# A change to a kernel

A Trainium2 kernel in raw Bass. Each change is traced through the code before it is run; then its result is given, and at the end why.

## The inputs

From the reference program:

~~~python
kernel_name = 'mk_gnn_ffn_d1_gnn_r8_b2bea6'
~~~

The reference program's inputs, by name, type and shape:

~~~text
x: float32 [1250, 512]
src: int32 [20000]
dst: int32 [20000]
edge_attr_64: float32 [20000, 64]
L0_gnn_W1: float32 [1088, 512]
L0_gnn_b1: float32 [512]
L0_gnn_W2: float32 [512, 512]
L0_gnn_b2: float32 [512]
L0_gnn_W3: float32 [1024, 512]
L0_gnn_b3: float32 [512]
L0_gnn_W4: float32 [512, 512]
L0_gnn_b4: float32 [512]
L0_gnn_gamma: float32 [512]
L0_gnn_beta: float32 [512]
L0_ffn_gate_weight: float32 [16, 512]
L0_ffn_w1: float32 [16, 256, 512]
L0_ffn_w2: float32 [16, 512, 256]
~~~

## The kernel

This version passes the check below. Parts that the changes do not touch are left out, as marked.

~~~python
from contextlib import ExitStack
import concourse.bass as bass
from concourse import mybir
F32 = mybir.dt.float32
F32R = mybir.dt.float32r
I32 = mybir.dt.int32
ALU = mybir.AluOpType
ACT = mybir.ActivationFunctionType
AX_X = mybir.AxisListType.X
NODES, HID, EDGES, EDIM = 1250, 512, 20000, 64
EXPERTS, FFN = 16, 256
P = 128
# ... lines 13 to 18 left out
TILES = (EDGES + BLOCKS * (P - 1)) // P
PAIRS = TILES // 2
# ... lines 21 to 25 left out
assert TILES % 2 == 0 and PAIRS % 2 == 1
# ... lines 27 to 37 left out
def f32(ap):
    return ap.bitcast(F32)
def need(eng, sem, n):
    if not isinstance(n, int) or n > 0:
        eng.wait_ge(sem, n)
def item(i, c):
    return i * 2 + c, c % 2, i + c // 2
def within(n, count):
    return not isinstance(n, int) or 0 <= n < count
def steps(eng, step, first, last, lo, hi):
    for s in range(first, lo):
# ... lines 49 to 54 left out
def gnn_ffn_kernel(nc, x, src, dst, edge_attr, W1, b1, W2, b2, W3, b3, W4, b4, gamma, beta, gate_w, w1, w2, out):
    top = ExitStack()
    with top:
# ... lines 58 to 61 left out
        ea_scr = dram("ea_scr", (EDGES + P, EDIM), F32)
        idx_scr = dram("idx_scr", (EDGES + P, 3), I32)
        mask_scr = dram("mask_scr", (EXPERTS, BLOCKS * NE), F32)
        def sb(name, shape, dt, ctx=top):
            return ctx.enter_context(nc.sbuf_tensor(name, shape, dt))
# ... lines 67 to 82 left out
        block_off = sb("block_off", [P, TILES], F32, edge_ctx)
        iota_n = sb("iota_n", [P, NE], F32, edge_ctx)
# ... lines 85 to 92 left out
def prologue(nc, T):
# ... lines 94 to 98 left out
    start_i, block_i, block_off, iota_n = T["start_i"], T["block_i"], T["block_off"], T["iota_n"]
# ... lines 100 to 102 left out
    with ctx:
        def sb(name, shape, dt):
            return ctx.enter_context(nc.sbuf_tensor(name, shape, dt))
        def pb(name, shape, dt=F32):
            return ctx.enter_context(nc.psum_tensor(name, shape, dt))
# ... lines 108 to 132 left out
        tail_ea = sb("tail_ea", [P, EDIM], F32)
# ... lines 134 to 136 left out
        first = sb("first", [P, BLOCKS + 2], F32)
# ... lines 138 to 150 left out
        carrier = sb("carrier", [1, 2], F32)
        ea_row = sb("ea_row", [EP, EDIM], F32)
# ... lines 153 to 158 left out
        names = ("w1_in w2_in wc_in bias_in dst_in src_in next_in rec_out tail_out ea_out next_set const pool_step dve_step "
                 "w1_hi w1_lo edge_hi bias_hi_ready bias_ready cnt_ready cnt_sum var_ready rstd_ready xn_ready op_zero op_ready "
                 "xt_tr xT_hi xT_lo a_ready b_ready a_out b_out meta_ready rank_step pos_ready scat_in scat_out row_ready carried").split()
        S = {n: sem(n) for n in names}
# ... lines 163 to 169 left out
        def _(sp):
# ... lines 171 to 182 left out
            for k in range(2):
                sp.dma_start(wc_raw[k * EDIM:(k + 1) * EDIM, :], W1[2 * HID:2 * HID + EDIM, :]).then_inc(S["wc_in"], 16)
            sp.wait_ge(S["xn_ready"], BLOCKS)
            sp.dma_start(w2_raw, W2.rearrange("(k p) n -> p k n", p=P)).then_inc(S["w2_in"], 16)
            def step(i, c):
                t, k, _ = item(i, c - 1)
                if within(t, BLOCKS):
                    sp.wait_ge(S["a_out"], t + 1)
                    sp.dma_start(src_rows[bass.ds(t, 1)].rearrange("a p d -> (a p) d"), tabs[:, k, 0, :]).then_inc(a_stored[k], 16)
                    sp.wait_ge(S["b_out"], t + 1)
                    sp.dma_start(dst_rows[bass.ds(t, 1)].rearrange("a p d -> (a p) d"), tabs[:, k, 1, :]).then_inc(b_stored[k], 16)
# ... lines 194 to 198 left out
        def _(pool):
# ... lines 200 to 208 left out
            c.inc(nc.gpsimd.iota(iota_n[:], [[1, NE]], base=0, channel_multiplier=0, allow_small_or_imprecise_dtypes=True))
# ... lines 210 to 227 left out
            def step(i, c):
                t, k, _ = item(i, c)
                if within(t, BLOCKS):
                    pool.wait_ge(S["xn_ready"], t + 1)
                    need(pool, S["xt_tr"], t - 1)
                    nc.gpsimd.tensor_copy(xn_op[0:NB, k, :], xn_all[:, bass.ds(t, 1), :].rearrange("p a d -> p (a d)")).then_inc(S["op_ready"], 1)
# ... lines 234 to 239 left out
            nc.gpsimd.memset(carrier[:], 0.0).then_inc(S["carried"], 1)
            with pool.If(unsorted > 0):
                pool.wait_ge(S["pos_ready"], 1)
                ea_cols = edge_attr.rearrange("(p j) d -> j p d", p=EP)
                with pool.Fori(0, EJ) as j:
                    pool.dma_start(ea_row[:], ea_cols[bass.ds(j, 1)].rearrange("a p d -> (a p) d")).then_inc(S["scat_in"], 16)
                    nc.gpsimd.tensor_copy(rec_row[:], rec_i[:, bass.ds(j, 1), :].rearrange("p a r -> p (a r)")).then_inc(S["row_ready"], 1)
                    nc.gpsimd.tensor_copy(pos_row[:], pos_i[:, bass.ds(j, 1)]).then_inc(S["row_ready"], 1)
# ... lines 248 to 250 left out
                    nc.gpsimd.tensor_tensor(carrier[0:1, 0:1], carrier[0:1, 1:2], carrier[0:1, 1:2], ALU.add).then_inc(S["carried"], 1)
                    pool.indirect_dma_start(out=ea_scr[:, :], out_offset=bass.IndirectOffsetOnAxis(ap=pos_row[:, 0:1], axis=0),
                                            in_=ea_row[:], in_offset=None).then_inc(S["scat_out"], 16)
                    pool.indirect_dma_start(out=idx_scr[:, :], out_offset=bass.IndirectOffsetOnAxis(ap=pos_row[:, 0:1], axis=0),
# ... lines 255 to 264 left out
        def _(act):
# ... lines 266 to 276 left out
            def step(i, c):
# ... lines 278 to 282 left out
                t, k, used = item(i, c - 1)
                if within(t, BLOCKS):
                    act.wait_ge(S["a_ready"], t + 1)
                    need(act, a_stored[k], used * 16)
# ... lines 287 to 293 left out
        def _(dve):
# ... lines 295 to 313 left out
            c.step(nc.vector.tensor_tensor(rs[:, 2, :], rs[:, 1, :], rs[:, 1, :], ALU.mult))
            c.step(nc.vector.scalar_tensor_tensor(out=rs[:, 3, :], in0=mv[:, :, 1], scalar=EPS, in1=rs[:, 2, :], op0=ALU.add, op1=ALU.mult))
            c.step(nc.vector.tensor_scalar(rs[:, 3, :], rs[:, 3, :], -0.5, 1.5, ALU.mult, ALU.add))
            c.step(nc.vector.tensor_tensor(rs[:, 2, :], rs[:, 1, :], rs[:, 3, :], ALU.mult))
            for t in range(BLOCKS):
                nc.vector.tensor_scalar(xn_all[:, t, :], x_raw[0:NB, t, :], mv[:, t, 0:1], rs[:, 2, t:t + 1], ALU.subtract, ALU.mult).then_inc(S["xn_ready"], 1)
            for k in range(2 * KC):
                dve.wait_ge(S["w1_hi"], k + 1)
                nc.vector.tensor_tensor(w1l[:, k, :], w1_raw[:, k, :], f32(w1h[:, k, :]), ALU.subtract).then_inc(S["w1_lo"], 1)
# ... lines 323 to 325 left out
            c.inc(nc.vector.tensor_scalar(minus_r[:], ones[0:2, :], -1.0, None, ALU.mult))
            c.step(nc.vector.tensor_tensor(bias_raw[:], bias_raw[:], f32(bias_hi[:]), ALU.subtract))
            c.step(nc.vector.tensor_scalar(bias_raw[:], bias_raw[:], row_is1[0:2, 1:2], None, ALU.mult))
            nc.vector.scalar_tensor_tensor(out=bias_r[:], in0=f32(bias_hi[:]), scalar=row_is1[0:2, 0:1], in1=bias_raw[:],
                                           op0=ALU.mult, op1=ALU.add).then_inc(S["bias_ready"], 1)
            dve.wait_ge(S["cnt_sum"], 1)
            c.inc(nc.vector.tensor_copy(first[:], ps_m[:, 0:BLOCKS + 2]))
            c.step(nc.vector.tensor_copy(row_off[:], ps_m[0:EP, 64:64 + BLOCKS + 2]))
            nc.vector.tensor_copy(flag_i[:], first[0:1, BLOCKS + 1:BLOCKS + 2]).then_inc(S["meta_ready"], 1)
            c.step(nc.vector.scalar_tensor_tensor(out=cnt_i[:], in0=first[:, 1:BLOCKS + 1], scalar=float(P - 1), in1=first[:, 0:BLOCKS],
                                                  op0=ALU.add, op1=ALU.subtract))
            c.step(nc.vector.tensor_scalar(cnt_i[:], cnt_i[:], 7, None, ALU.arith_shift_right))
            c.step(nc.vector.tensor_copy(nt[:], cnt_i[:]))
            c.step(nc.vector.tensor_tensor_scan(out=tbase[:, 1:BLOCKS + 1], data0=ones[:, 0:BLOCKS], data1=nt[:], initial=0.0,
                                                op0=ALU.mult, op1=ALU.add))
            c.step(nc.vector.scalar_tensor_tensor(out=off[:], in0=tbase[:], scalar=-float(P), in1=first[:, 0:BLOCKS + 1],
                                                  op0=ALU.mult, op1=ALU.add))
            c.inc(nc.vector.tensor_tensor(doff[:], off[:, 1:BLOCKS + 1], off[:, 0:BLOCKS], ALU.subtract))
# ... lines 344 to 347 left out
            for b in range(BLOCKS):
                c.inc(nc.vector.tensor_scalar(reached[:, b, :], reached[:, b, :], doff[:, b:b + 1], None, ALU.mult))
            c.wait()
            c.step(nc.vector.tensor_reduce(out=start_f[:], in_=reached[:].rearrange("p b t -> p t b"), axis=AX_X, op=ALU.add))
            c.step(nc.vector.scalar_tensor_tensor(out=start_f[:], in0=iota_t[:], scalar=float(P), in1=start_f[:], op0=ALU.mult, op1=ALU.add))
            c.inc(nc.vector.tensor_scalar(start_i[:], start_f[:], float(EDGES), None, ALU.min))
            c.inc(nc.vector.tensor_copy(block_i[:], block_f[:]))
            c.inc(nc.vector.tensor_scalar(block_off[:], block_f[:], float(NB), None, ALU.mult))
            c.wait()
            unsorted = dve.value_load(flag_i[0:1, 0:1], min_val=0, max_val=EDGES)
            with dve.If(unsorted > 0):
                for b in range(BLOCKS + 1):
                    ins = nc.vector.tensor_tensor_scan(out=rank[:, b, :], data0=below[:, BLOCKS, :], data1=below[:, b, :],
                                                       initial=row_off[:, b:b + 1], op0=ALU.mult, op1=ALU.add)
                ins.then_inc(S["rank_step"], 1)
                dve.wait_ge(S["rank_step"], 1)
                nc.vector.tensor_tensor(rank[:, 0:BLOCKS, :], rank[:, 1:BLOCKS + 1, :], rank[:, 0:BLOCKS, :], ALU.subtract).then_inc(S["rank_step"], 1)
                nc.vector.tensor_tensor(below[:, 0:BLOCKS, :], below[:, 1:BLOCKS + 1, :], below[:, 0:BLOCKS, :], ALU.subtract).then_inc(S["rank_step"], 1)
                dve.wait_ge(S["rank_step"], 3)
                for b in range(BLOCKS):
                    ins = nc.vector.tensor_scalar(rank[:, b, :], rank[:, b, :], first[0:EP, b:b + 1], -1.0, ALU.add, ALU.add)
                ins.then_inc(S["rank_step"], 1)
                dve.wait_ge(S["rank_step"], 4)
                nc.vector.tensor_tensor(rank[:, 0:BLOCKS, :], rank[:, 0:BLOCKS, :], below[:, 0:BLOCKS, :], ALU.mult).then_inc(S["rank_step"], 1)
                dve.wait_ge(S["rank_step"], 5)
                nc.vector.tensor_reduce(out=pos_f[:], in_=rank[:, 0:BLOCKS, :].rearrange("p b j -> p j b"), axis=AX_X, op=ALU.add).then_inc(S["rank_step"], 1)
                dve.wait_ge(S["rank_step"], 6)
                nc.vector.tensor_copy(pos_i[:], pos_f[:]).then_inc(S["pos_ready"], 1)
            def step(i, c):
                t, k, _ = item(i, c)
                if within(t, BLOCKS):
                    dve.wait_ge(S["xT_hi"], t + 1)
                    nc.vector.tensor_tensor(xTl[:, k, :], ps_t[:, k, 0:KC * NE], f32(xTh[:, k, :]), ALU.subtract).then_inc(S["xT_lo"], 1)
                t, k, used = item(i, c - 1)
                if within(t, BLOCKS):
                    dve.wait_ge(S["b_ready"], t + 1)
                    need(dve, b_stored[k], used * 16)
                    nc.vector.tensor_copy(tabs[:, k, 1, :], ps_b[0:NB, k, :]).then_inc(S["b_out"], 1)
            steps(dve, step, 0, BLOCKS, 4, BLOCKS - 1)
            dve.wait_ge(S["edge_hi"], 2)
            nc.vector.tensor_tensor(W2l[:], w2_raw, f32(W2h[:]), ALU.subtract).then_inc(S["dve_step"], 1)
            nc.vector.tensor_tensor(Wcl[:], wc_raw[:], f32(Wch[:]), ALU.subtract).then_inc(S["dve_step"], 1)
        @block.tensor
        def _(pe):
            pe.wait_ge(S["const"], 1)
            pe.wait_ge(S["cnt_ready"], 1)
            nc.tensor.matmul(ps_m[:, 0:BLOCKS + 2], ones[0:EP, :], row_cnt[:], start=True, stop=True)
            nc.tensor.matmul(ps_m[0:EP, 64:64 + BLOCKS + 2], tri[:], row_cnt[:], start=True, stop=True).then_inc(S["cnt_sum"], 1)
            pe.wait_ge(S["w1_lo"], 2 * KC)
            pe.wait_ge(S["bias_ready"], 1)
            def step(i, c):
                t, k, _ = item(i, c)
                if within(t, BLOCKS):
                    pe.wait_ge(S["op_ready"], t + 1)
                    need(pe, S["xT_lo"], t - 1)
                    for q in range(KC):
                        ins = nc.tensor.transpose(ps_t[:, k, q * NE:(q + 1) * NE], xn_op[:, k, q * P:(q + 1) * P], ident[0:NE, 0:NE])
                    ins.then_inc(S["xt_tr"], 1)
                t, k, _ = item(i, c - 1)
                if within(t, BLOCKS):
                    pe.wait_ge(S["xT_lo"], t + 1)
                    for n, ps, ready, free in ((0, ps_a, "a_ready", "a_out"), (1, ps_b, "b_ready", "b_out")):
                        o = ps[0:NE, k, :]
                        need(pe, S[free], t - 1)
                        if n == 1:
                            nc.tensor.matmul(o, plus_r[:, 0:NE], bias_r[:, 0, :], start=True, stop=False)
                        for q in range(KC):
                            hi, lo = xTh[:, k, q * NE:(q + 1) * NE], xTl[:, k, q * NE:(q + 1) * NE]
                            nc.tensor.matmul(o, hi, w1h[:, n * KC + q, :], start=(q == 0 and n == 0), stop=False)
                            nc.tensor.matmul(o, hi, w1l[:, n * KC + q, :], start=False, stop=False)
                            ins = nc.tensor.matmul(o, lo, w1h[:, n * KC + q, :], start=False, stop=(q == KC - 1))
                        ins.then_inc(S[ready], 1)
            steps(pe, step, 0, BLOCKS, 4, BLOCKS - 1)
    nc.clear_and_free_semaphores(sems)
    nc.all_engine_barrier()
def edge_phase(nc, T):
    W2h, W2l, Wch, Wcl = T["W2h"], T["W2l"], T["Wch"], T["Wcl"]
    ident, minus_r, bias_r, half_col, iota_n = T["ident"], T["minus_r"], T["bias_r"], T["half_col"], T["iota_n"]
    start_i, block_i, block_off, agg = T["start_i"], T["block_i"], T["block_off"], T["agg"]
    src_table, dst_table, ea_scr, idx_scr = T["src_table"], T["dst_table"], T["ea_scr"], T["idx_scr"]
    ctx, sems = ExitStack(), []
    with ctx:
        def sb(name, shape, dt=F32):
            return ctx.enter_context(nc.sbuf_tensor(name, shape, dt))
        def sem(name):
            sems.append(nc.alloc_semaphore(name))
            return sems[-1]
        idx_sl = sb("idx_sl", [P, 2, 2, 3], I32)
        ea_sl = sb("ea_sl", [P, 2, 2, EDIM])
        ea_hl = sb("ea_hl", [P, 2, 2, 2 * EDIM], F32R)
        eaT = sb("eaT", [2 * EDIM, 2, 2, P], F32R)
        gath = sb("gath", [P, 2, 2, HID])
        pre = sb("pre", [P, 2, 2, HID])
        act1 = sb("act1", [P, 2, 2, HID])
        act2 = sb("act2", [P, 2, 2, HID])
        hTh = sb("hTh", [P, 2, 2, HID], F32R)
        hTl = sb("hTl", [P, 2, 2, HID], F32R)
# ... lines 445 to 451 stand in the diff
        ps_2 = ctx.enter_context(nc.psum_tensor("ps_2", [P, 2, 2, HID], F32))
# ... lines 453 to 460 stand in the diff
        @block.sync
        def _(sp):
            def step(i, c):
                q, k, used = item(i, c + 4)
# ... lines 465 to 470 stand in the diff
                        sp.dma_start(ea_sl[:, k, j, :], ea_scr[bass.ds(first, P), :]).then_inc(ea_in[k], 16)
            steps(sp, step, FIRST, LAST, LO, HI)
        @block.gpsimd
# ... lines 474 to 479 stand in the diff
            def step(i, c):
                b, kb, used = item(i, c + 2)
                if within(b, PAIRS):
                    pool.wait_ge(src_gath[kb], used * 32 + 32)
                    carry(b, 1, S["dst_free"])
                    for j in range(2):
# ... lines 486 to 491 stand in the diff
                    need(pool, S["sum_ps"], q - 1)
                    nc.gpsimd.tensor_tensor(msg_lo[:, k], act2[:, k], f32(msg_hi[:, k]), ALU.subtract).then_inc(S["msg_lo_ready"], 1)
                g, kg, used = item(i, c + 3)
                if within(g, PAIRS):
                    pool.wait_ge(idx_in[kg], used * 32 + 32)
                    need(pool, S["pre_ready"], g - 1)
                    carry(g, 0, S["src_free"])
                    for j in range(2):
                        pool.indirect_dma_start(out=gath[:, kg, j, :], out_offset=None, in_=src_table[:, :],
                                                in_offset=bass.IndirectOffsetOnAxis(ap=idx_sl[:, kg, j, 0:1], axis=0)).then_inc(src_gath[kg], 16)
            steps(pool, step, FIRST, LAST, LO, HI)
        @block.scalar
        def _(act):
            nc.scalar.preload_act_table_set(EXP_LN_SET)
            def step(i, c):
                q, k, _ = item(i, c)
                first = within(q, PAIRS)
                q2, k2, _ = item(i, c - 2)
                second = within(q2, PAIRS)
                if second:
# ... lines 512 to 525 stand in the diff
                if first:
                    act.wait_ge(S["sq1"], q + 1)
                    nc.scalar.activation(act1[:, k], act1[:, k], ACT.Ln, bias=half_col[:], scale=0.5).then_inc(S["ln1"], 1)
                if second:
                    act.wait_ge(S["sq2"], q2 + 1)
                    nc.scalar.activation(act2[:, k2], act2[:, k2], ACT.Ln, bias=half_col[:], scale=0.5).then_inc(S["ln2"], 1)
                if first:
                    act.wait_ge(S["ln1"], q + 1)
                    nc.scalar.activation(act1[:, k], act1[:, k], ACT.Exp, scale=-1.0).then_inc(S["quot1"], 1)
                if second:
                    act.wait_ge(S["ln2"], q2 + 1)
                    nc.scalar.activation(act2[:, k2], act2[:, k2], ACT.Exp, scale=-1.0).then_inc(S["quot2"], 1)
                n, kn, _ = item(i, c + 1)
                if within(n, PAIRS):
                    act.wait_ge(S["pre_ready"], n + 1)
                    need(act, S["hT_ps"], n - 1)
                    nc.scalar.activation(act1[:, kn], pre[:, kn], ACT.Exp).then_inc(S["exp1"], 1)
            steps(act, step, FIRST, LAST, LO, HI)
        @block.vector
        def _(dve):
            def step(i, c):
                q, k, _ = item(i, c)
# ... lines 548 to 553 stand in the diff
                    nc.vector.tensor_copy(eaT[:, kn], ps_1[:, :, 0:P]).then_inc(S["eaT_ready"], 1)
# ... lines 555 to 565 stand in the diff
                if within(n, PAIRS):
                    dve.wait_ge(S["lin1_ps"], n + 1)
                    dve.wait_ge(both_gath[kn], used * 32 + 32)
                    need(dve, S["h_ready"], n - 1)
                    nc.vector.tensor_tensor(pre[:, kn], ps_1[:], gath[:, kn], ALU.add).then_inc(S["pre_ready"], 1)
                a, ka, _ = item(i, c - 4)
                if within(a, PAIRS):
                    rows = []
                    for j in range(2):
                        b = dve.value_load(block_i[0:1, bass.ds(a * 2 + j, 1)], min_val=0, max_val=BLOCKS - 1)
                        rows.append(agg[:, bass.ds(b, 1), :].rearrange("p a d -> p (a d)"))
                r, kr, _ = item(i, c - 1)
# ... lines 578 to 606 stand in the diff
            steps(dve, step, FIRST, LAST, LO, HI)
        @block.tensor
        def _(pe):
            def step(i, c):
                n, kn, _ = item(i, c + 1)
                r, kr, _ = item(i, c - 1)
                m, km, _ = item(i, c - 4)
                def lin2(j, d, part, weights, last=False):
                    return nc.tensor.matmul(ps_2[:, kr, j, :], part[:, kr, j, d * P:(d + 1) * P], weights[:, d, :], start=False, stop=last)
                if within(n, PAIRS):
                    pe.wait_ge(S["split"], n + 1)
                    need(pe, S["summed"], (n - 5) * 2)
                    for j in range(2):
                        ins = nc.tensor.transpose(ps_1[:, j, 0:P], f32(ea_hl[:, kn, j, :]), ident[:])
                    ins.then_inc(S["eaT_ps"], 1)
                if within(r, PAIRS):
                    pe.wait_ge(S["h_ready"], r + 1)
                    need(pe, S["hT_lo"], r)
                    for j in range(2):
                        for d in range(KC):
                            ins = nc.tensor.transpose(ps_h[:, j, d * P:(d + 1) * P], act1[:, kr, j, d * P:(d + 1) * P], ident[:])
                    ins.then_inc(S["hT_ps"], 1)
                if within(n, PAIRS):
                    pe.wait_ge(S["eaT_ready"], n + 1)
                    for j in range(2):
                        nc.tensor.matmul(ps_1[:, j, :], eaT[:, kn, j, :], Wch[:], start=True, stop=False)
                        ins = nc.tensor.matmul(ps_1[:, j, :], eaT[:, kn, j, :], Wcl[:], start=False, stop=True)
                    ins.then_inc(S["lin1_ps"], 1)
                if within(r, PAIRS):
                    need(pe, S["msg_ready"], r - 1)
                    for j in range(2):
                        nc.tensor.matmul(ps_2[:, kr, j, :], minus_r[:], bias_r[:, 1, :], start=True, stop=False)
                    pe.wait_ge(S["hT_hi"], r + 1)
                    for d in range(KC):
                        lin2(0, d, hTh, W2h)
# ... lines 642 to 648 stand in the diff
                        nc.tensor.matmul(ps_1[0:NE, j, :], onehot[:, km, j, :], msg_hi[:, km, j, :], start=True, stop=False)
                        ins = nc.tensor.matmul(ps_1[0:NE, j, :], onehot[:, km, j, :], msg_lo[:, km, j, :], start=False, stop=True)
                    ins.then_inc(S["sum_ps"], 1)
                if within(r, PAIRS):
                    for d in range(KC):
                        lin2(1, d, hTh, W2h)
                        lin2(1, d, hTh, W2l)
                    pe.wait_ge(S["hT_lo"], r + 1)
                    for j in range(2):
                        for d in range(KC):
                            ins = lin2(j, d, hTl, W2h, d == KC - 1)
                    ins.then_inc(S["lin2_ps"], 1)
            steps(pe, step, FIRST, LAST, LO, HI)
    nc.clear_and_free_semaphores(sems)
    nc.all_engine_barrier()
def node_phase(nc, T):
    ident, minus_r, plus_r, bias_r = T["ident"], T["minus_r"], T["plus_r"], T["bias_r"]
    half_col, eps_col, agg, xn_all = T["half_col"], T["eps_col"], T["agg"], T["xn_all"]
    x1_all, xlTh, xlTl = T["x1_all"], T["xlTh"], T["xlTl"]
    KK = 2 * KC
    ctx = ExitStack()
    with ctx:
        def sb(name, shape, dt=F32):
            return ctx.enter_context(nc.sbuf_tensor(name, shape, dt))
        def pb(name, shape):
            return ctx.enter_context(nc.psum_tensor(name, shape, F32))
        def sem(name):
            return ctx.enter_context(nc.semaphore("n_" + name))
        w_raw = sb("w_raw", [P, KK, HID])
        w3h = sb("w3h", [P, KK, HID], F32R)
        w3l = sb("w3l", [P, KK, HID], F32R)
        w4h = sb("w4h", [P, KC, HID], F32R)
        w4l = sb("w4l", [P, KC, HID], F32R)
        gamma_b = sb("gamma_b", [NB, HID])
        beta_b = sb("beta_b", [NB, HID])
        x_sl = sb("x_sl", [NB, 2, HID])
        cat_op = sb("cat_op", [NE, 2, 2 * HID])
        catTh = sb("catTh", [P, 2, KK * NE], F32R)
        catTl = sb("catTl", [P, 2, KK * NE], F32R)
        u = sb("u", [NE, 2, HID])
        uTh = sb("uTh", [P, 2, KC * NE], F32R)
        uTl = sb("uTl", [P, 2, KC * NE], F32R)
        y = sb("y", [NB, 2, HID])
        xl_op = sb("xl_op", [NE, 2, HID])
        stats = sb("n_stats", [NB, 6])
        mv = sb("n_mv", [NB, 2, 2])
        rs = sb("n_rs", [NB, 2, 5])
        ps_c = pb("ps_c", [P, 2, 512])
        ps_u = pb("ps_u", [P, 2, 512])
        ps_v = pb("ps_v", [P, 512])
        ps_o = pb("ps_o", [P, 2, 512])
        ps_x = pb("ps_x", [P, 512])
        names = ("w3_in w4_in gb_in w3_hi w3_lo w4_hi w4_lo zeroed op_ready cat_ps cat_hi cat_lo lin_ps bounded exp sq ln quot "
                 "u_ready uT_ps uT_hi uT_lo out_ps y_ready xb_ready post var_y rstd_y var_x rstd_x xl_ready x1_done xlT_ps xlT_hi xlT_lo").split()
        S = {n: sem(n) for n in names}
        x_in = [sem(f"x_in{k}") for k in range(2)]
        block = ctx.enter_context(nc.Block())
        FIRST, LAST, LO, HI = -1, BLOCKS + 1, 5, BLOCKS - 2
        @block.sync
        def _(sp):
            sp.dma_start(w_raw[:], T["W3"].rearrange("(k p) n -> p k n", p=P)).then_inc(S["w3_in"], 16)
            sp.dma_start(gamma_b[:], T["gamma"].rearrange("(a n) -> a n", a=1).to_broadcast([NB, HID])).then_inc(S["gb_in"], 16)
            sp.dma_start(beta_b[:], T["beta"].rearrange("(a n) -> a n", a=1).to_broadcast([NB, HID])).then_inc(S["gb_in"], 16)
            sp.wait_ge(S["w3_lo"], KC)
            sp.dma_start(w_raw[:, 0:KC, :], T["W4"].rearrange("(k p) n -> p k n", p=P)).then_inc(S["w4_in"], 16)
            x_rows = T["x"].rearrange("(i p) d -> i p d", p=NB)
            def step(i, c):
                t, k, _ = item(i, c + 1)
                if within(t, BLOCKS):
                    need(sp, S["x1_done"], t - 1)
                    sp.dma_start(x_sl[:, k, :], x_rows[bass.ds(t, 1)].rearrange("a p d -> (a p) d")).then_inc(x_in[k], 16)
            steps(sp, step, FIRST, LAST, LO, HI)
        @block.gpsimd
        def _(pool):
            nc.gpsimd.memset(cat_op[:], 0.0).then_inc(S["zeroed"], 1)
            nc.gpsimd.memset(u[:], 0.0).then_inc(S["zeroed"], 1)
            nc.gpsimd.memset(xl_op[:], 0.0).then_inc(S["zeroed"], 1)
            pool.wait_ge(S["zeroed"], 3)
            def step(i, c):
                t, k, _ = item(i, c + 1)
                if within(t, BLOCKS):
                    need(pool, S["cat_ps"], t - 1)
                    nc.gpsimd.tensor_copy(cat_op[0:NB, k, 0:HID], xn_all[:, bass.ds(t, 1), :].rearrange("p a d -> p (a d)"))
                    nc.gpsimd.tensor_copy(cat_op[0:NB, k, HID:2 * HID], agg[:, bass.ds(t, 1), :].rearrange("p a d -> p (a d)")).then_inc(S["op_ready"], 1)
            steps(pool, step, FIRST, LAST, LO, HI)
        @block.scalar
        def _(act):
# ... lines 736 to 747 left out
            def step(i, c):
# ... lines 749 to 761 left out
                if within(t, BLOCKS):
                    act.wait_ge(S["exp"], t + 1)
                    nc.scalar.activation(u[0:NB, k, :], u[0:NB, k, :], ACT.Square, bias=1.0).then_inc(S["sq"], 1)
# ... lines 765 to 774 left out
                if within(p, BLOCKS):
                    act.wait_ge(S["xlT_ps"], p + 1)
                    nc.scalar.activation(xlTh[:, :, bass.ds(p * NE, NE)], ps_x[:, 0:KC * NE].rearrange("p (q n) -> p q n", q=KC), ACT.Copy).then_inc(S["xlT_hi"], 1)
            steps(act, step, FIRST, LAST, LO, HI)
        @block.vector
        def _(dve):
            for q in range(KK):
                dve.wait_ge(S["w3_hi"], q + 1)
                nc.vector.tensor_tensor(w3l[:, q, :], w_raw[:, q, :], f32(w3h[:, q, :]), ALU.subtract).then_inc(S["w3_lo"], 1)
            for q in range(KC):
                dve.wait_ge(S["w4_hi"], q + 1)
                nc.vector.tensor_tensor(w4l[:, q, :], w_raw[:, q, :], f32(w4h[:, q, :]), ALU.subtract).then_inc(S["w4_lo"], 1)
# ... lines 787 to 789 left out
            def step(i, c):
                p, kp, used = item(i, c - 2)
                if within(p, BLOCKS):
# ... lines 793 to 795 left out
                    def newton(n, ready, m):
                        dve.wait_ge(S[ready], p * 2 + 2)
                        link(m, nc.vector.tensor_tensor(rs[:, n, 2:3], rs[:, n, 1:2], rs[:, n, 1:2], ALU.mult))
                        link(m + 1, nc.vector.scalar_tensor_tensor(out=rs[:, n, 3:4], in0=mv[:, n, 1:2], scalar=EPS, in1=rs[:, n, 2:3], op0=ALU.add, op1=ALU.mult))
                        link(m + 2, nc.vector.tensor_scalar(rs[:, n, 4:5], rs[:, n, 3:4], -0.5, 1.5, ALU.mult, ALU.add))
                        link(m + 3, nc.vector.tensor_tensor(rs[:, n, 2:3], rs[:, n, 1:2], rs[:, n, 4:5], ALU.mult))
                    tile = (slice(None), bass.ds(p, 1), slice(None))
# ... lines 803 to 805 left out
                    nc.vector.tensor_tensor(yk, xn_all[tile].rearrange("p a d -> p (a d)"), ps_o[0:NB, kp, :], ALU.subtract).then_inc(S["y_ready"], 1)
                    dve.wait_ge(S["y_ready"], p + 1)
                    link(1, nc.vector.bn_stats(out=stats[:], in_=yk))
                    dve.wait_ge(x_in[kp], used * 16 + 16)
# ... lines 810 to 813 left out
                    link(6, nc.vector.scalar_tensor_tensor(out=yk, in0=yk, scalar=mv[:, 0, 0:1], in1=gamma_b[:], op0=ALU.subtract, op1=ALU.mult))
                    link(7, nc.vector.scalar_tensor_tensor(out=yk, in0=yk, scalar=rs[:, 0, 2:3], in1=xk, op0=ALU.mult, op1=ALU.add))
# ... lines 816 to 820 left out
                    nc.vector.tensor_scalar(xl_op[0:NB, kp, :], yk, mv[:, 1, 0:1], rs[:, 1, 2:3], ALU.subtract, ALU.mult).then_inc(S["xl_ready"], 1)
# ... lines 822 to 827 left out
                if within(v, BLOCKS):
                    dve.wait_ge(S["uT_hi"], v + 1)
                    nc.vector.tensor_tensor(uTl[:, kv, :], ps_v[:, 0:KC * NE], f32(uTh[:, kv, :]), ALU.subtract).then_inc(S["uT_lo"], 1)
                n, kn, _ = item(i, c + 1)
                if within(n, BLOCKS):
                    dve.wait_ge(S["cat_hi"], n + 1)
                    nc.vector.tensor_tensor(catTl[:, kn, :].rearrange("p (a n) -> p a n", a=2), ps_c[:, :, 0:KC * NE],
                                            f32(catTh[:, kn, :]).rearrange("p (a n) -> p a n", a=2), ALU.subtract).then_inc(S["cat_lo"], 1)
                if within(p, BLOCKS):
                    dve.wait_ge(S["xlT_hi"], p + 1)
                    cols = (slice(None), slice(None), bass.ds(p * NE, NE))
                    nc.vector.tensor_tensor(xlTl[cols], ps_x[:, 0:KC * NE].rearrange("p (q n) -> p q n", q=KC), f32(xlTh[cols]), ALU.subtract).then_inc(S["xlT_lo"], 1)
                if within(t, BLOCKS):
                    dve.wait_ge(S["quot"], t + 1)
                    nc.vector.scalar_tensor_tensor(out=u[0:NB, k, :], in0=u[0:NB, k, :], scalar=1.0, in1=ps_u[0:NB, k, :],
                                                   op0=ALU.subtract, op1=ALU.mult).then_inc(S["u_ready"], 1)
# ... lines 844 to 894 left out
def ffn_phase(nc, T):
# ... lines 896 to 901 left out
    with ctx:
        def sb(name, shape, dt=F32):
            return ctx.enter_context(nc.sbuf_tensor(name, shape, dt))
        def pb(name, shape):
            return ctx.enter_context(nc.psum_tensor(name, shape, F32))
        def sem(name):
            return ctx.enter_context(nc.semaphore("f_" + name))
# ... lines 909 to 945 left out
        names = ("gate_in const gateT_ps gate_hi gate_lo log_ps log_out lg_ps step a_step d_step mask_ready maskT_ps maskT_out "
                 "mask_stored gw_ps gw_out cnt_ps w1T_ps w1T_hi w1T_lo h_ps h_act h_sum hm_step y_step hm_ready mean_ps y_done yT_ps y_out res_ps res_done").split()
        S = {n: sem(n) for n in names}
# ... lines 949 to 954 left out
        def _(sp):
# ... lines 956 to 958 left out
            def step(i, c):
                e, k, used = item(i, c + 1)
                if within(e, E):
                    need(sp, S["w1T_ps"], (e - 1) * FC)
                    sp.dma_start(w1_raw[:, k], w1_rows[bass.ds(e, 1)].rearrange("a p c d -> (a p) c d")).then_inc(w1_in[k], 16)
                e, k, used = item(i, c)
                if within(e, E):
# ... lines 966 to 970 left out
                    sp.dma_start(mask_b[:, k], mask_scr[bass.ds(e, 1), :].to_broadcast([P, TOK])).then_inc(mask_in[k], 16)
                    need(sp, S["y_done"], e - 1)
                    sp.dma_start(w2_raw[:, k], w2_rows[bass.ds(e, 1)].rearrange("a p q f -> (a p) q f")).then_inc(w2_in[k], 16)
# ... lines 974 to 1014 left out
        def _(dve):
            dve.wait_ge(S["gate_hi"], 1)
            nc.vector.tensor_tensor(gateTl[:].rearrange("p q e -> p (q e)"), ps_w[:, 0:KC * E], f32(gateTh[:]).rearrange("p q e -> p (q e)"), ALU.subtract).then_inc(S["gate_lo"], 1)
# ... lines 1018 to 1024 left out
            def largest(src, n, hot):
                c.step(nc.vector.tensor_reduce(out=best[:, n, :], in_=src, axis=AX_X, op=ALU.max))
                c.step(nc.vector.tensor_tensor(rank_a[:], src, spread(best[:, n, :]), ALU.is_equal))
                c.step(nc.vector.tensor_tensor(rank_a[:], rank_a[:], order, ALU.mult))
                c.step(nc.vector.tensor_reduce(out=best[:, 2 + n, :], in_=rank_a[:], axis=AX_X, op=ALU.max))
                c.step(nc.vector.tensor_tensor(hot, order, spread(best[:, 2 + n, :]), ALU.is_equal))
            largest(lg[:], 0, hot1[:])
            c.step(nc.vector.scalar_tensor_tensor(out=flat(rank_b[:]), in0=flat(hot1[:]), scalar=-1e30, in1=flat(lg[:]), op0=ALU.mult, op1=ALU.add))
            largest(rank_b[:], 1, hot2[:])
            nc.vector.tensor_tensor(wt[:, 0, :], best[:, 1, :], best[:, 0, :], ALU.subtract).then_inc(S["d_step"], 1)
            c.step(nc.vector.tensor_tensor(mask[:], hot1[:], hot2[:], ALU.add))
            nc.vector.tensor_scalar(flat(mask[:]), flat(mask[:]), valid[:, 0:1], None, ALU.mult).then_inc(S["mask_ready"], 1)
# ... lines 1037 to 1041 left out
            c.step(nc.vector.tensor_tensor(wt[:, 2, :], wt[:, 3, :], wt[:, 1, :], ALU.mult))
            c.inc(nc.vector.tensor_tensor(hot1[:], hot1[:], spread(wt[:, 3, :]), ALU.mult))
            c.step(nc.vector.tensor_tensor(hot2[:], hot2[:], spread(wt[:, 2, :]), ALU.mult))
# ... lines 1045 to 1048 left out
            def step(i, c):
                e, k, used = item(i, c)
                n, kn, _ = item(i, c + 1)
                o, ko, oused = item(i, c - 1)
                for f in range(FC):
                    if within(n, E):
                        dve.wait_ge(S["w1T_hi"], n * FC + (f + 1))
                        nc.vector.tensor_tensor(w1Tl[:, kn, f, :], ps_w[:], f32(w1Th[:, kn, f, :]), ALU.subtract).then_inc(S["w1T_lo"], 1)
                    if f == 0 and within(o, E):
                        dve.wait_ge(S["mean_ps"], o + 1)
                        dve.wait_ge(w2_in[ko], oused * 16 + 16)
                        for q in range(KC):
                            need(dve, S["y_step"], o * KC + q)
                            ins = nc.vector.tensor_tensor_reduce(out=junk_y[:], in0=w2_raw[:, ko, q, :], in1=ps_b[:, 0:FFN], scale=1.0, scalar=0.0,
                                                                 op0=ALU.mult, op1=ALU.add, accum_out=y_col[:, ko, q:q + 1])
                            ins.then_inc(S["y_step"], 1)
                        dve.wait_ge(S["y_step"], o * KC + KC)
                        nc.vector.tensor_copy(yT[:, :, bass.ds(o, 1)].rearrange("p q a -> p (q a)"), y_col[:, ko, :]).then_inc(S["y_done"], 1)
                    if within(e, E):
                        dve.wait_ge(S["h_act"], e * FC + (f + 1))
                        dve.wait_ge(mask_in[k], used * 16 + 16)
                        need(dve, S["h_sum"], e * FC + f)
                        nc.vector.tensor_tensor_reduce(out=junk_h[:], in0=hs[:, f, :], in1=mask_b[:, k, :], scale=1.0, scalar=0.0,
                                                       op0=ALU.mult, op1=ALU.add, accum_out=hsum[:, k, f:f + 1]).then_inc(S["h_sum"], 1)
                if within(e, E):
                    dve.wait_ge(S["h_sum"], e * FC + FC)
                    nc.vector.tensor_scalar(hm[:, k, :], hsum[:, k, :], inv[:, bass.ds(e, 1)], None, ALU.mult).then_inc(S["hm_step"], 1)
                    dve.wait_ge(S["hm_step"], e + 1)
                    for f in range(FC):
                        ins = nc.vector.tensor_scalar(hm_b[:, k, f, :], ones[:], hm[:, k, f:f + 1], None, ALU.mult)
# ... lines 1079 to 1175 left out
~~~

## The check

Each version is built for the chip and then run in the instruction-level simulator with its race detector on. The run must end, and the outputs must be finite and agree with the reference within bounds. A version can fail by a data race, a semaphore race, a deadlock, NaN or inf, wrong values, a read of memory that it has not written, or a refusal by the build. The simulator fills memory that was never written with NaN and refuses most reads of bytes that still belong to an earlier tile. The race detector takes semaphore waits and drains, with what follows from them, as order. Queue order serves between TensorE's matmuls and transposes, except in the row-tile case below; on another engine it does not order a compute instruction's write after an earlier compute instruction's read, whatever the distance. It also counts as data races, when nothing orders them, two engines on one PSUM bank and 32-partition quadrant, reads included; two matmuls from different row tiles of one tiling mode into one bank and quadrant; and two Pool instructions in which different Q7 cores both read or both write the same 16 partitions, the cores being counted from each operand's start partition. A wait on an engine's compute instruction covers its earlier compute instructions. Most reads of SBUF or PSUM bytes last written under another tensor's name are refused, padding included.

## Change 1, to the kernel above

~~~diff
--- before.py
+++ after.py
@@ -445,7 +445,7 @@
         msg_hi = sb("msg_hi", [P, 2, 2, HID], F32R)
         msg_lo = sb("msg_lo", [P, 2, 2, HID], F32R)
         dloc = sb("dloc", [P, TILES])
-        carrier = sb("e_carrier", [1, 2, 2])
+        carrier = sb("e_carrier", [1, 3, 2])
         onehot = sb("onehot", [P, 2, 2, NE], F32R)
         ps_1 = ctx.enter_context(nc.psum_tensor("ps_1", [P, 2, HID], F32))
         ps_h = ctx.enter_context(nc.psum_tensor("ps_h", [P, 2, HID], F32))
@@ -453,8 +453,8 @@
         def slots(name):
             return [sem(f"{name}{k}") for k in range(2)]
         idx_in, ea_in, src_gath, both_gath = slots("idx_in"), slots("ea_in"), slots("src_gath"), slots("both_gath")
-        names = ("ea_hi split eaT_ps eaT_ready lin1_ps pre_ready exp1 inc1 sq1 ln1 quot1 h_ready hT_ps hT_hi hT_lo lin2_ps "
-                 "exp2 inc2 sq2 ln2 quot2 msg_ready msg_hi_ready msg_lo_ready onehot_ready sum_ps summed src_free dst_free").split()
+        names = ("ea_hi split dst_ready eaT_ps eaT_ready lin1_ps pre_ready exp1 inc1 sq1 ln1 quot1 h_ready hT_ps hT_hi hT_lo lin2_ps "
+                 "exp2 inc2 sq2 ln2 quot2 msg_ready msg_hi_ready msg_lo_ready onehot_ready sum_ps summed src_free dst_free ea_free").split()
         S = {n: sem("e_" + n) for n in names}
         block = ctx.enter_context(nc.Block())
         FIRST, LAST, LO, HI = -4, PAIRS + 3, 7, PAIRS - 5
@@ -465,6 +465,7 @@
                 if within(q, PAIRS):
                     need(sp, both_gath[k], used * 32)
                     need(sp, S["split"], q - 1)
+                    need(sp, S["dst_ready"], q - 1)
                     for j in range(2):
                         first = sp.value_load(start_i[0:1, bass.ds(q * 2 + j, 1)], min_val=0, max_val=EDGES)
                         sp.dma_start(idx_sl[:, k, j, :], idx_scr[bass.ds(first, P), :]).then_inc(idx_in[k], 16)
@@ -474,6 +475,7 @@
         def _(pool):
             nc.gpsimd.memset(carrier[:, 0, :], 0.0).then_inc(S["src_free"], 1)
             nc.gpsimd.memset(carrier[:, 1, :], 0.0).then_inc(S["dst_free"], 1)
+            nc.gpsimd.memset(carrier[:, 2, :], 0.0).then_inc(S["ea_free"], 1)
             def carry(n, row, passed):
                 pool.wait_ge(passed, n + 1)
                 nc.gpsimd.tensor_tensor(carrier[:, row, 0:1], carrier[:, row, 1:2], carrier[:, row, 1:2], ALU.add).then_inc(passed, 1)
@@ -486,6 +488,13 @@
                         pool.indirect_dma_start(out=gath[:, kb, j, :], out_offset=None, in_=dst_table[:, :],
                                                 in_offset=bass.IndirectOffsetOnAxis(ap=idx_sl[:, kb, j, 1:2], axis=0),
                                                 compute_op=ALU.add).then_inc(both_gath[kb], 16)
+                if within(b, PAIRS):
+                    pool.wait_ge(ea_in[kb], used * 32 + 32)
+                    need(pool, S["eaT_ps"], b - 1)
+                    carry(b, 2, S["ea_free"])
+                    nc.gpsimd.tensor_copy(ea_hl[:, kb, :, 0:EDIM], ea_sl[:, kb]).then_inc(S["ea_hi"], 1)
+                    pool.wait_ge(S["ea_hi"], b + 1)
+                    nc.gpsimd.tensor_tensor(ea_hl[:, kb, :, EDIM:2 * EDIM], ea_sl[:, kb], f32(ea_hl[:, kb, :, 0:EDIM]), ALU.subtract).then_inc(S["split"], 1)
                 q, k, _ = item(i, c - 3)
                 if within(q, PAIRS):
                     pool.wait_ge(S["msg_hi_ready"], q + 1)
@@ -512,14 +521,14 @@
                     act.wait_ge(S["lin2_ps"], q2 + 1)
                     need(act, S["msg_lo_ready"], q2 - 1)
                     nc.scalar.activation(act2[:, k2], ps_2[:, k2], ACT.Exp, scale=-1.0).then_inc(S["exp2"], 1)
-                if first:
-                    act.wait_ge(S["inc1"], q + 1)
-                    nc.scalar.activation(act1[:, k], act1[:, k], ACT.Square).then_inc(S["sq1"], 1)
                 r, kr, _ = item(i, c - 1)
                 if within(r, PAIRS):
                     act.wait_ge(S["hT_ps"], r + 1)
                     need(act, S["lin2_ps"], r - 1)
                     nc.scalar.activation(hTh[:, kr], ps_h[:], ACT.Copy).then_inc(S["hT_hi"], 1)
+                if first:
+                    act.wait_ge(S["inc1"], q + 1)
+                    nc.scalar.activation(act1[:, k], act1[:, k], ACT.Square).then_inc(S["sq1"], 1)
                 if second:
                     act.wait_ge(S["inc2"], q2 + 1)
                     nc.scalar.activation(act2[:, k2], act2[:, k2], ACT.Square).then_inc(S["sq2"], 1)
@@ -548,6 +557,11 @@
                 first = within(q, PAIRS)
                 q2, k2, _ = item(i, c - 2)
                 n, kn, used = item(i, c + 1)
+                g, kg, _ = item(i, c - 3)
+                if within(g, PAIRS):
+                    dve.wait_ge(S["quot2"], g + 1)
+                    nc.vector.scalar_tensor_tensor(out=act2[:, kg], in0=act2[:, kg], scalar=1.0, in1=ps_2[:, kg],
+                                                   op0=ALU.subtract, op1=ALU.mult).then_inc(S["msg_ready"], 1)
                 if within(n, PAIRS):
                     dve.wait_ge(S["eaT_ps"], n + 1)
                     need(dve, S["lin1_ps"], n - 1)
@@ -555,11 +569,7 @@
                 if within(q2, PAIRS):
                     dve.wait_ge(S["exp2"], q2 + 1)
                     nc.vector.tensor_scalar(act2[:, k2], act2[:, k2], EXP_MAX, 1.0, ALU.min, ALU.add).then_inc(S["inc2"], 1)
-                g, kg, _ = item(i, c - 3)
                 if within(g, PAIRS):
-                    dve.wait_ge(S["quot2"], g + 1)
-                    nc.vector.scalar_tensor_tensor(out=act2[:, kg], in0=act2[:, kg], scalar=1.0, in1=ps_2[:, kg],
-                                                   op0=ALU.subtract, op1=ALU.mult).then_inc(S["msg_ready"], 1)
                     need(dve, S["sum_ps"], g - 1)
                     dve.wait_ge(S["msg_ready"], g + 1)
                     nc.vector.tensor_copy(msg_hi[:, kg], act2[:, kg]).then_inc(S["msg_hi_ready"], 1)
@@ -578,29 +588,22 @@
                 if within(r, PAIRS):
                     dve.wait_ge(S["hT_hi"], r + 1)
                     nc.vector.tensor_tensor(hTl[:, kr], ps_h[:], f32(hTh[:, kr]), ALU.subtract).then_inc(S["hT_lo"], 1)
-                if within(g, PAIRS):
-                    dve.wait_ge(S["split"], g + 1)
-                    for j in range(2):
-                        ins = nc.vector.tensor_scalar(onehot[:, kg, j, :], iota_n[:], dloc[:, bass.ds(g * 2 + j, 1)], None, ALU.is_equal)
-                    ins.then_inc(S["onehot_ready"], 1)
-                if within(a, PAIRS):
-                    dve.wait_ge(S["sum_ps"], a + 1)
-                    for j in range(2):
+                for j in range(2):
+                    if within(a, PAIRS):
+                        dve.wait_ge(S["sum_ps"], a + 1)
                         need(dve, S["summed"], a * 2 + j)
                         nc.vector.tensor_tensor(rows[j], rows[j], ps_1[0:NB, j, :], ALU.add).then_inc(S["summed"], 1)
+                    if within(g, PAIRS):
+                        dve.wait_ge(S["dst_ready"], g + 1)
+                        nc.vector.tensor_scalar(onehot[:, kg, j, :], iota_n[:], dloc[:, bass.ds(g * 2 + j, 1)], None, ALU.is_equal).then_inc(S["onehot_ready"], 1)
                 if first:
                     dve.wait_ge(S["quot1"], q + 1)
                     nc.vector.scalar_tensor_tensor(out=act1[:, k], in0=act1[:, k], scalar=1.0, in1=pre[:, k],
                                                    op0=ALU.subtract, op1=ALU.mult).then_inc(S["h_ready"], 1)
-                l, kl, used = item(i, c + 2)
+                l, kl, lused = item(i, c + 2)
                 if within(l, PAIRS):
-                    dve.wait_ge(ea_in[kl], used * 32 + 32)
-                    dve.wait_ge(idx_in[kl], used * 32 + 32)
-                    need(dve, S["eaT_ps"], l - 1)
-                    nc.vector.tensor_copy(ea_hl[:, kl, :, 0:EDIM], ea_sl[:, kl]).then_inc(S["ea_hi"], 1)
-                    nc.vector.tensor_tensor(dloc[:, bass.ds(l * 2, 2)], idx_sl[:, kl, :, 2], block_off[:, bass.ds(l * 2, 2)], ALU.subtract)
-                    dve.wait_ge(S["ea_hi"], l + 1)
-                    nc.vector.tensor_tensor(ea_hl[:, kl, :, EDIM:2 * EDIM], ea_sl[:, kl], f32(ea_hl[:, kl, :, 0:EDIM]), ALU.subtract).then_inc(S["split"], 1)
+                    dve.wait_ge(idx_in[kl], lused * 32 + 32)
+                    nc.vector.tensor_tensor(dloc[:, bass.ds(l * 2, 2)], idx_sl[:, kl, :, 2], block_off[:, bass.ds(l * 2, 2)], ALU.subtract).then_inc(S["dst_ready"], 1)
                 if within(n, PAIRS):
                     dve.wait_ge(S["exp1"], n + 1)
                     nc.vector.tensor_scalar(act1[:, kn], act1[:, kn], EXP_MAX, 1.0, ALU.min, ALU.add).then_inc(S["inc1"], 1)
@@ -642,7 +645,7 @@
                         lin2(0, d, hTh, W2l)
                 if within(m, PAIRS):
                     need(pe, S["summed"], m * 2)
-                    pe.wait_ge(S["onehot_ready"], m + 1)
+                    pe.wait_ge(S["onehot_ready"], m * 2 + 2)
                     pe.wait_ge(S["msg_lo_ready"], m + 1)
                     pe.wait_ge(S["pre_ready"], min(m + 6, PAIRS) if isinstance(m, int) else m + 6)
                     for j in range(2):
~~~

### Trace

1. The diff, in order.
   - `carrier` grows from [1,2,2] to [1,3,2].
   - Semaphores `dst_ready` and `ea_free` are added.
   - SP also waits on `dst_ready`.
   - Pool gets a third memset and a block that writes both halves of `ea_hl`.
   - ACT runs `hTh` before the first `Square`.
   - DVE's `msg_ready` operation moves to the step's front.
   - `onehot` and `summed` interleave per j, and `onehot_ready` is incremented per j.
   - DVE's `ea_hl` work goes; the `dloc` subtraction stays and increments `dst_ready`.
   - PE's wait becomes `m * 2 + 2`.

2. Indices. `item(i, c)` gives pair `2i+c`, slot `c%2`, use `i+c//2`. With s = 2i+c:
   - SP loads pair s+4.
   - Pool does dst gather and split for s+2, msg_lo for s-3, src gather for s+3.
   - DVE does `dloc` for s+2, `pre` for s+1, message and onehot for s-3, sums for s-4.
   - PE does transpose and lin1 for s+1, lin2 for s-1, sum for s-4.

3. `carrier` row 2. The memset takes `ea_free` to 1. `carry(0, 2, ...)` waits for 1 and raises it to 2; pair 1 waits for 2. Each write to row 2 element 0 thus follows the previous one by a wait. Element 1 is written by the memset, which the wait for 1 covers. One partition means one core in each operand. Rows 0 and 1 keep separate bytes.

4. Can SP overwrite `ea_sl` too early? Pair 2 (slot 0, used 1) needs `both_gath[0]` ≥ 32 and `split` ≥ 1. The `split` increment is on Pool's second operation, which reads `ea_sl`, and Pool's first precedes it through `ea_hi`. Pair 10 needs `split` ≥ 9, so pair 8 is done. Both old readers are covered.

5. Can SP overwrite `idx_sl` too early? Its readers are the two gathers and DVE's `dloc`. Formerly `split`, issued by DVE after `dloc`, covered the latter; Pool's `split` no longer does. The new `need(sp, S["dst_ready"], q - 1)` gives pair 2 a wait for 1 and pair 10 a wait for 9. The source gather is covered through `src_gath` before the dst gather, and that through `both_gath`.

6. Input counts. Pool waits `ea_in[kb]` ≥ used*32+32: pair 0 needs 32, pair 2 needs 64, two DMAs of 16 each. No later load can fill this count, because SP issues pair b+2 only after `split` ≥ b+1. DVE's `idx_in[kl]` wait is likewise protected by `dst_ready` ≥ l+1. A full multiple is awaited, as the Trainium skill's DMA page requires.

7. `ea_hl` on Pool. The write for pair b reuses the slot of b-2. PE's read is covered by `need(pool, S["eaT_ps"], b - 1)`. Pool's own earlier read of the high half is covered too, since PE waited for `split` of b-2 before the transpose. The new high-half read follows `pool.wait_ge(S["ea_hi"], b + 1)`. All operands are in SBUF and start at partition 0 over 128 partitions, so each core stays in its own 16. The output F32R from `gpsimd.tensor_tensor` is the form of `msg_lo`. The copy to F32R is elementwise with an output dtype conversion; the Trainium skill does not say how Pool rounds F32R. No printed line makes this illegal.

8. Who waits on the split result? PE waits `split` ≥ n+1 before transposing pair n. DVE's onehot formerly used `split` to order `dloc`; it now waits `dst_ready` ≥ g+1. `dloc` for g was written at step g-2, five steps before step g+3. Each pair uses its own two columns, so slots are never reused.

9. Could Pool's new block close a cycle? At Pool step s it needs `eaT_ps` of pair s, made at PE step s-1 from the split made at Pool step s-2. PE step s needs the split of s+1, made at Pool step s-1. Pool's msg_lo at step s needs DVE step s's `msg_hi_ready`, which needs PE's transpose of s+1, hence only Pool step s-1. Pool's final gather needs `pre_ready` of s+1 from DVE step s, whose gather for s+1 also came at Pool step s-1. At the start, Pool step -2 splits pair 0 after SP loaded it at step -4; PE step -1 transposes it. No cycle.

10. The moved message. At DVE step s it waits for `quot2` of s-3, completed by ACT step s-1. It uses `act2` and `ps_2` of slot (s-3)%2. PE writes that `ps_2` slot again for r=s-1 only after `msg_ready` ≥ r-1 = s-2, exactly pair s-3 done. ACT's `exp2` at step s reads the other slot, two other banks. The copy into `msg_hi` still waits `msg_ready` ≥ g+1.

11. ACT reorder. `hTh` for s-1 waits for PE's `hT_ps`, which needs `h_ready` of s-1 and `hT_lo` of s-2, both from DVE step s-1. PE's earlier waits in step s are `split` of s+1 and `summed` ≥ 2(s-4), pairs to s-5, also DVE step s-1. `Square` for s needs `inc1` from DVE's end of step s-1. DVE's `quot1` wait comes after its `exp2` and `hT_hi` waits and its `inc2` increment, so ACT can reach it. Slots of `act1` for s and s-1 differ.

12. Interleaved loop. For pair a=0, `summed` waits are 0 and 1, then it reaches 2; the second row update waits for the first even if both tiles share a block. PE's next transpose into `ps_1`, at step s+1, needs 2(s-3) = 2a+2, both sums done. PE's sum at step s needs `pre_ready` s+2, raised before DVE awaits `sum_ps`, so this pair of waits does not lock.

13. `onehot`. Overwriting pair g-2's slot follows `need(dve, S["sum_ps"], g - 1)`, executed before the message-high copy. Pair 0 raises `onehot_ready` to 2 and PE waits for 2; pair 10 needs 22. At the last pair, the wait is 2*PAIRS, matching two increments for every pair. No stale `m + 1` wait is printed.

14. Edges. At the drain, `within` stops splits and `dst_ready` at PAIRS, while consumers need at most PAIRS. `lused` belongs to `l`; Pool's `used` still belongs to `b`. The rest of the elided DVE lines is unaltered and not assumed otherwise.

15. The weightiest new access is Pool writing `ea_hl` over a slot read by PE and by Pool itself; `need(pool, S["eaT_ps"], b - 1)` closes it. The next is SP over `idx_sl`, closed by `dst_ready`. No fault was found, so the forecast is a pass, with small doubt on Pool's F32R copy.

Verdict before the run: it passes the check (chance of passing: 88 in 100).

### Result

The version failed with a data race.

~~~text
PsumBankConflict: PSUM bank conflict (core 0): PE WRITE(ps_1) and the earlier DVE READ(ps_1) both use PSUM bank 0, partitions 0-31, and nothing orders them: the earlier instruction is DVE instruction #121 and engine PE is only synchronized with DVE instructions through #120.
Prior Instruction I-2138 : DVE TensorTensor wait:S[both_gath0]>=32 out=[dt.float32@pre_set:[[2048, 128], [1, 1024]]] in=[dt.float32@ps_1_set:[[1024, 128], [1, 1024]], dt.float32@gath_set:[[2048, 128], [1, 1024]]] op=AluOpType.add  update:S[e_pre_ready]++1
Current Instruction I-3035 :  PE Matmult wait:S[e_split]>=2 out=[dt.float32@ps_1_set:[[1024, 128], [1, 128]]] in=[dt.float32@ident_set:[[128, 128], [1, 128]], dt.float32@ea_hl_set+256:[[512, 128], [1, 128]]] start_tensor_calc=True stop_tensor_calc=True is_transpose=True tile_size=(128, 128) tile_position=(0, 0) 
~~~

## Trying a fix

The earlier DVE read is `pre` for pair 0 (`both_gath0` ≥ 32, slot 0, used 0). The later PE write is the transpose of pair 1 into `ps_1`, which waits for `split` ≥ 2. DVE used to increment that `split` at the end of its step -1, after `pre` of pair 0. The change moves the increment to Pool's step -1, and Pool waits only for inputs and for `eaT_ps` before it, so PE is synchronized with DVE only to #120, not #121. `need(pe, S["summed"], (n - 5) * 2)` is empty for n up to 5; from n = 6 it follows `pre` of pair n-1. A repair must supply the completion of `pre` for pair n-1, that is `pre_ready` ≥ n, before the transpose. PE's front is the place: returning `split` to DVE would undo the aim. The other printed consumers of `split` have their cover.

~~~diff
--- before.py
+++ after.py
@@ -619,4 +619,5 @@
                 if within(n, PAIRS):
                     pe.wait_ge(S["split"], n + 1)
+                    need(pe, S["pre_ready"], n)
                     need(pe, S["summed"], (n - 5) * 2)
                     for j in range(2):
~~~

Pair 1 now waits for `pre_ready` ≥ 1, the increment of the racing read, and every later pair n waits for pair n-1. DVE produces that in step n-2, from lin1 of PE's step n-2 and gathers of Pool's step n-3, so no cycle arises. The count never exceeds PAIRS-1, and pair 0 skips the wait. The remaining risk is another order that DVE's old `split` gave, or Pool's F32R copy; neither shows in the printed lines. Chance of passing: 88 in 100.

The patched version passed the check.

The run confirms that the missing order was between `pre` and the next transpose; the patched version was not run on a chip. The patch cures the fault and gives up only the overlap of the first transposes with the preceding `pre`. No other printed place needs mending. One detail of the cause is off: "and for `eaT_ps`" does not hold for pair 1, where `need(pool, S["eaT_ps"], b - 1)` gets 0 and waits for nothing.

## Why change 1 failed

The check wants an order between two engines on one PSUM bank and quadrant. Before the change, `pe.wait_ge(S["split"], n + 1)` gave it, since DVE raised `split` after its add. Pair 2 is exposed too: Pool's earlier gather proves only `pre_ready` ≥ 1. From pair 3, PE's previous-step `hT_lo` wait covers the add. A chip would be exposed (not run): the Trainium skill's PSUM page says such a collision raises an error and corrupts reads.

The trace in hindsight. Step 8 went wrong. It found that "PE waits `split` ≥ n+1 before transposing pair n" and treated the wait only as data readiness, without asking what else the old DVE increment covered. Writing out DVE step -1 in order would have shown it. Step 5 did this exercise for `idx_sl`, but it was not done for PE. Step 7 checked the Pool writes to `ea_hl`, not the bank that the transpose writes. Step 12 tested the next transpose into `ps_1` against the sums, but never against the `pre` reads. Step 15 therefore named the wrong riskiest place. The slot counts in steps 4, 5, 10 and 13 recount correctly, and the patched version leaves those lines as they were.

To carry over. When a semaphore increment moves to another engine, list every wait on it and every earlier instruction of the old engine that the wait covered, other buffers and PSUM banks included. Check the first trips separately, since `need` drops waits for zero or less and later-stage waits are not yet present.
